# A change to a kernel

A Trainium2 kernel in raw Bass. Each change is traced through the code before it is run; then its result is given, and at the end why.

## The inputs

The reference program's inputs, by name, type and shape:

~~~text
L0_attn_x: float32 [4, 1024, 128]
L0_attn_wq: float32 [1, 128, 128]
L0_attn_wk: float32 [1, 128, 128]
L0_attn_wv: float32 [1, 128, 128]
L0_attn_wo: float32 [1, 128, 128]
L0_ffn_gate_weight: float32 [8, 128]
L0_ffn_W1: float32 [8, 128, 512]
L0_ffn_b1: float32 [8, 512]
L0_ffn_W2: float32 [8, 512, 128]
L0_ffn_b2: float32 [8, 128]
L0_ffn_Ws1: float32 [128, 512]
L0_ffn_bs1: float32 [512]
L0_ffn_Ws2: float32 [512, 128]
L0_ffn_bs2: float32 [128]
~~~

## The kernel

This version passes the check below. Parts that the changes do not touch are left out, as marked.

~~~python
from contextlib import ExitStack
import concourse.bass as bass
from concourse import mybir
ALU = mybir.AluOpType
ACT = mybir.ActivationFunctionType
AX = mybir.AxisListType
F32 = mybir.dt.float32
F32R = mybir.dt.float32r
BF16 = mybir.dt.bfloat16
I32 = mybir.dt.int32
P = 128
EPS = 1e-5
# ... lines 13 to 18 left out
def moe_layer(nc, x_in, wq_in, wk_in, wv_in, wo_in, gate_in, W1_in, b1_in, W2_in, b2_in,
              Ws1_in, bs1_in, Ws2_in, bs2_in, cos_in, sin_in, out):
    B, T, D = x_in.shape
    E, _, F = W1_in.shape
    assert D == P and F % P == 0 and T % 512 == 0
    TB = T // P
    NT = B * TB
    S = B * T
    NF = F // P
    K_TOP = 2 * S
    CH = 512
    NC = S // CH
# ... lines 31 to 37 stand in the diff
    NROWS = ROWS_GW + E
    with ExitStack() as ctx:
        def sb(name, shape, dt):
            return ctx.enter_context(nc.sbuf_tensor(name, shape, dt))
        def pb(name, shape, dt):
            return ctx.enter_context(nc.psum_tensor(name, shape, dt))
        def sem(name):
            return ctx.enter_context(nc.semaphore(name))
        ident = sb("ident", [P, P], F32)
# ... lines 47 to 50 left out
        pick_b = sb("pick_b", [P, E, P], BF16)
        costab = sb("costab", [P, T], F32)
        sintab = sb("sintab", [P, T], F32)
# ... lines 54 to 57 left out
        cols = sb("cols", [P, NROWS], F32)
        gw_hi = sb("gw_hi", [P, P], F32R)
        gw_lo = sb("gw_lo", [P, P], F32R)
        x2 = sb("x2", [P, NT, D], F32)
        xn = sb("xn", [P, TB, D], F32)
        xn2 = sb("xn2", [P, TB, D], F32)
        xnT = sb("xnT", [P, T], F32)
        q = sb("q", [P, T], F32)
        k = sb("k", [P, T], F32)
        v = sb("v", [P, TB, D], F32)
        prob = sb("prob", [P, 2, T], F32)
# ... lines 69 to 78 left out
        nw = sb("nw", [P, 3, NT], F32)
        nwi = sb("nwi", [P, NT], I32)
        xT_hi = sb("xT_hi", [P, S], F32R)
        xT_lo = sb("xT_lo", [P, S], F32R)
        lg = sb("lg", [P, E, NT], F32)
        ra = sb("ra", [P, E, NT], F32)
        rb = sb("rb", [P, E, NT], F32)
# ... lines 86 to 93 stand in the diff
        eq_b = sb("eq_b", [P, E * NT], BF16)
        zeros = sb("zeros", [P, E * NT], F32)
        g_parts = sb("g_parts", [P, NT, 3, E], BF16)
        gT = sb("gT", [P, S], BF16)
        lgT = sb("lgT", [P, T], F32)
        w_raw = sb("w_raw", [P, 2, 2 * F], F32)
        w_hi = sb("w_hi", [P, 2, 2 * F], F32R)
        w_lo = sb("w_lo", [P, 2, 2 * F], F32R)
        h = [prob[:].rearrange("p a (f c) -> p (a f) c", c=CH), probT[:].rearrange("p a (f t) c -> p (a f) (t c)", f=2)]
        h_hi = sb("h_hi", [P, 2, NF, CH], F32R)
        h_lo = sb("h_lo", [P, 2, NF, CH], F32R)
        bias_now = sb("bias_now", [P, 2, NF], F32)
        gate_bc = sb("gate_bc", [P, 2, CH], F32)
        nothing_v = sb("nothing_v", [P, 1], F32)
        gated = sb("gated", [P, 2, CH], F32)
        outT = sb("outT", [P, S], F32)
        q_cos, q_sin, k_cos, k_sin = (outT[:, n * T:(n + 1) * T] for n in range(4))
        big = [pb(f"big{i}", [P, 1024], F32) for i in range(2)]
        turn = [pb(f"turn{i}", [P, 512], F32) for i in range(2)]
        summ = [pb(f"summ{i}", [P, 512], F32) for i in range(2)]
        hbank = [big[f // 2][:, (f % 2) * 512:(f % 2) * 512 + 512] for f in range(NF)]
# ... lines 115 to 121 left out
        s_xn2 = sem("normed2_ready")
        s_xnp = sem("normed1_turned")
        s_xnT = sem("normed1_turned_copied")
        s_xn2p = sem("normed2_turned")
        s_proj = sem("projection_summed")
        s_vp = sem("values_summed")
        s_lgp = sem("logits_summed")
# ... lines 129 to 138 left out
        s_hi2 = sem("normed2_hi_ready")
        s_lo2 = sem("normed2_lo_ready")
        s_lg = sem("logits_copied")
# ... lines 142 to 146 left out
        s_wlo = sem("expert_weights_lo_ready")
        s_bias = sem("expert_bias_copied")
        s_h = sem("hidden_chunk_summed")
        s_gelu = sem("gelu_chunk_ready")
        s_hp = sem("hidden_hi_ready")
        s_hilo = sem("hidden_split_ready")
        s_y = sem("expert_step_summed")
        s_gbank = sem("gate_rows_spread")
        s_gbc = sem("gate_rows_copied")
        s_gated = sem("expert_step_gated")
        s_acc = sem("expert_step_added")
        s_cnt = sem("count_ready")
        s_tot = sem("count_summed")
# ... lines 160 to 169 left out
        def _(sp):
            sp.dma_start(x2[:, 0:TB, :], x_in[0, :, :].rearrange("(t p) d -> p t d", p=P)).then_inc(s_x, 16)
            sp.dma_start(x2[:, TB:NT, :],
                         x_in[1:B, :, :].rearrange("b (t p) d -> p (b t) d", p=P)).then_inc(s_xr, 16)
# ... lines 174 to 176 left out
            def w1_of(e):
                return W1_in[bass.ds(e, 1), :, :].rearrange("a d f -> d (a f)")
            def w2_of(e):
                return W2_in[bass.ds(e, 1), :, :].rearrange("a (c p) d -> p (a c) d", p=P)
# ... lines 181 to 183 left out
            with nc.sync.Fori(0, E // 2 - 1) as ep:
                for par in range(2):
                    sp.wait_ge(s_wlo, ep * 2 + (par + 2))
                    load_expert(par, w1_of(ep * 2 + (par + 1)), w2_of(ep * 2 + (par + 1)))
            sp.wait_ge(s_wlo, E)
            load_expert(0, w1_of(E - 1), w2_of(E - 1))
            for b in range(B):
# ... lines 191 to 193 left out
            sp.wait_ge(s_out, 16 * B)
        @block.gpsimd
        def _(pool):
            g = nc.gpsimd
            n = [0]
            def then(ins):
                n[0] += 1
                ins.then_inc(s_pool0, 1)
                pool.wait_ge(s_pool0, n[0])
            then(g.memset(ident[:], 0.0))
            then(g.affine_select(out=ident[:], in_=ident[:], compare_op=ALU.not_equal, fill=1.0, base=0,
                                 pattern=[[-1, P]], channel_multiplier=1))
            g.tensor_copy(ident_b[:], ident[:]).then_inc(s_const, 1)
            then(g.memset(mask_b[:], 0.0))
            g.affine_select(out=mask_b[:], in_=mask_b[:], compare_op=ALU.is_ge, fill=MASKED, base=0,
# ... lines 209 to 211 left out
            g.affine_select(out=before_b[:], in_=before_b[:], compare_op=ALU.is_ge, fill=1.0, base=0,
                            pattern=[[-1, P]], channel_multiplier=1).then_inc(s_const, 1)
            then(g.memset(pick_b[:], 0.0))
            for part in range(3):
                then(g.affine_select(out=pick_b[:], in_=pick_b[:], compare_op=ALU.not_equal, fill=1.0,
                                     base=-part * E, pattern=[[-1, E], [0, P]], channel_multiplier=1))
            g.memset(gw_hi[:].bitcast(F32), 0.0).then_inc(s_const, 1)
            g.memset(gw_lo[:].bitcast(F32), 0.0).then_inc(s_const, 1)
            g.memset(gT[:].bitcast(F32), 0.0).then_inc(s_const, 1)
            g.memset(gate_bc[:, 1, :], 1.0).then_inc(s_const, 1)
            g.memset(zeros[:], 0.0).then_inc(s_const, 1)
            def add_query(b):
                pool.wait_ge(s_rot, b * 4 + 2)
                g.tensor_tensor(q[:], q_cos, q_sin, ALU.add).then_inc(s_qk, 1)
            add_query(0)
            with nc.gpsimd.Fori(0, B - 1) as b:
                pool.wait_ge(s_s, b * TB + TB)
                add_query(b + 1)
            pool.wait_ge(s_qk, 2 * B)
            for half in range(2):
                g.memset(outT[:, half * (S // 2):(half + 1) * (S // 2)], 0.0).then_inc(s_acc, 1)
            def split_weights(par, n_whi):
                pool.wait_ge(s_whi, n_whi)
                g.tensor_tensor(w_lo[:, par, :], w_raw[:, par, :], w_hi[:, par, :].bitcast(F32),
                                ALU.subtract).then_inc(s_wlo, 1)
            def accumulate(done, c, par):
# ... lines 238 to 249 stand in the diff
                if split:
                    split_weights(1 - par, e + 2)
                with nc.gpsimd.Fori(1, NC // 2) as cp:
                    for j in range(2):
                        accumulate(e * NC + (cp * 2 + j), cp * 2 + j, j)
            with nc.gpsimd.Fori(0, E // 2 - 1) as ep:
                expert(ep * 2 + 1, 1, True)
                expert(ep * 2 + 2, 0, True)
            expert(E - 1, 1, True)
            expert(E, 0, False)
        @block.scalar
        def _(act):
# ... lines 262 to 270 left out
            act.dma_start(rows[ROWS_B1:ROWS_B1 + NF, :], bs1_in.rearrange("(c p) -> c p", p=P)).then_inc(s_w, 16)
            act.dma_start(rows[ROWS_B1 + NF:ROWS_B2, :], b1_in.rearrange("e (c p) -> (e c) p", p=P)).then_inc(s_w, 16)
# ... lines 273 to 280 left out
            a.copy(wvo[:, 1, :], turn[0][:, 0:P]).then_inc(s_act0, 1)
            act.wait_ge(s_pe0, 2)
            a.copy(cols[:], turn[1][:, 0:NROWS]).then_inc(s_act0, 1)
            act.wait_ge(s_act0, 3)
            act.wait_ge(s_const, 6)
            a.copy(gw_hi[:, 0:E], cols[:, ROWS_GW:NROWS]).then_inc(s_act0, 1)
            act.wait_ge(s_pe0, 3)
            a.copy(wp[:], turn[0][:, 0:P]).then_inc(s_act0, 1)
            def split_weights(par, n_raw):
                act.wait_ge(s_raw, n_raw)
                a.copy(w_hi[:, par, :], w_raw[:, par, :]).then_inc(s_whi, 1)
            def turn_copy(b):
                act.wait_ge(s_xnp, b + 1)
                a.copy(xnT[:], big[1][:]).then_inc(s_xnT, 1)
            def hi_copy(b):
                act.wait_ge(s_xn2p, b + 1)
                a.copy(xT_hi[:, bass.ds(b * T, T)], big[1][:]).then_inc(s_hi2, 1)
            def logits_copy(b):
                act.wait_ge(s_lgp, b + 1)
                a.copy(lgT[:], big[1][:]).then_inc(s_lg, 1)
            def exps(b, n):
                i = ORDER[n]
                act.wait_ge(s_max, b * TB + (n + 1))
                a.activation(prob[:, n % 2, 0:(i + 1) * P], big[0][:, 0:(i + 1) * P], ACT.Exp,
                             bias=neg_max[:, i:i + 1], accum_out=row_sum[:, i:i + 1]).then_inc(s_prob, 1)
            def batch(b, post, prep):
                exps(b, 0)
                act.wait_ge(s_vp, b + 1)
                a.copy(v[:].rearrange("p t d -> p (t d)"), big[1][:]).then_inc(s_v, 1)
                used = 0
                for n in range(TB):
# ... lines 312 to 314 left out
                    for lo in range(0, i + 1, 4):
                        m = min(4, i + 1 - lo)
                        act.wait_ge(s_turn, b * TURNS + (used + 1))
                        a.copy(probT[:, n % 2, lo:lo + m, :].rearrange("p t c -> p (t c)"),
                               turn[used % 2][:, 0:m * P]).then_inc(s_probT, 1)
                        used += 1
                    if n + 1 < TB:
                        exps(b, n + 1)
                    if n == 0 and prep:
                        turn_copy(b + 1)
                    if n == 1 and post:
# ... lines 326 to 369 stand in the diff
            expert(E, 0, False)
        @block.tensor
        def _(pe):
            t = nc.tensor
            pe.wait_ge(s_const, 9)
            pe.wait_ge(s_w, 15 * 16)
            t.transpose(turn[0][:, 0:P], wvo[:, 0, :], ident[:]).then_inc(s_pe0, 1)
            t.transpose(turn[1][:, 0:NROWS], rows[:], ident[0:NROWS, 0:NROWS]).then_inc(s_pe0, 1)
# ... lines 378 to 380 left out
            def turn_normed(b):
                for i in range(TB):
                    pe.wait_ge(s_xn, b * TB + (i + 1))
                    m = t.transpose(big[1][:, i * P:(i + 1) * P], xn[:, i, :], ident[:])
                m.then_inc(s_xnp, 1)
            def turn_normed2(b):
                for i in range(TB):
                    pe.wait_ge(s_xn2, b * TB + (i + 1))
                    m = t.transpose(big[1][:, i * P:(i + 1) * P], xn2[:, i, :], ident[:])
                m.then_inc(s_xn2p, 1)
            def project(w, slot):
                for c in range(T // 512):
# ... lines 393 to 399 left out
                m.then_inc(s_vp, 1)
            def logits(b):
                for c in range(T // 512):
                    at = bass.ds(b * T + c * 512, 512)
                    for n, (gg, xx) in enumerate(((gw_hi, xT_hi), (gw_hi, xT_lo), (gw_lo, xT_hi))):
                        m = t.matmul(big[1][:, c * 512:(c + 1) * 512], gg[:], xx[:, at],
# ... lines 406 to 412 stand in the diff
                m.then_inc(s_lgT, 1)
            def scores(b, n):
                i = ORDER[n]
                for c in range(0, (i + 1) * P, 512):
                    m = min(512, (i + 1) * P - c)
                    t.matmul(big[0][:, c:c + m], q[:, i * P:(i + 1) * P], k[:, c:c + m],
# ... lines 419 to 421 left out
            def batch(b, post, prep):
                pe.wait_ge(s_qk, b * 2 + 2)
                scores(b, 0)
                values()
                used = 0
                for n in range(TB):
                    i = ORDER[n]
                    pe.wait_ge(s_prob, b * TB + (n + 1))
                    first = used
                    for lo in range(0, i + 1, 4):
                        if used >= 2:
                            pe.wait_ge(s_probT, b * TURNS + (used - 1))
                        for j in range(lo, min(lo + 4, i + 1)):
                            m = t.transpose(turn[used % 2][:, (j - lo) * P:(j - lo + 1) * P],
                                            prob[:, n % 2, j * P:(j + 1) * P], ident[:])
                        m.then_inc(s_turn, 1)
                        used += 1
                    if n + 1 < TB:
                        scores(b, n + 1)
# ... lines 441 to 444 left out
                    for j in range(i + 1):
                        if j % 4 == 0:
                            pe.wait_ge(s_probT, b * TURNS + (first + j // 4 + 1))
                        m = t.matmul(summ[n % 2][:, 0:P], probT[:, n % 2, j, :], v[:, j, :],
                                     start=(j == 0), stop=(j == i))
                    m.then_inc(s_att, 1)
                    if n == 0 and prep:
                        turn_normed(b + 1)
                    if n == 1 and post:
                        if prep:
                            pe.wait_ge(s_xnT, b + 2)
                        turn_normed2(b - 1)
                    if 2 <= n < 6 and prep:
                        if n == 2:
                            pe.wait_ge(s_xnT, b + 2)
                            if post:
                                pe.wait_ge(s_lo2, b)
                        else:
                            pe.wait_ge(s_rot, b * 4 + (n + 2))
                        project(n - 2, 1)
                    if n == 6 and post:
                        pe.wait_ge(s_hi2, b)
                        pe.wait_ge(s_lo2, b)
                        if prep:
                            pe.wait_ge(s_rot, b * 4 + 8)
# ... lines 470 to 475 stand in the diff
            project(0, 0)
            project(1, 1)
            pe.wait_ge(s_rot, 1)
            project(2, 0)
            pe.wait_ge(s_rot, 2)
            project(3, 1)
            batch(0, False, True)
# ... lines 483 to 493 stand in the diff
                return m
            def hidden(c, s, w, f, first=False):
                if not first:
                    pe.wait_ge(s_gelu, s * NF + (f + 1 - NF))
                at = bass.ds(c * CH, CH)
                split_products(hbank[f], w, f * P, (xT_hi[:, at], xT_lo[:, at]), True, True).then_inc(s_h, 1)
            def output(s, w, par, f):
                if f % 2 == 0:
                    pe.wait_ge(s_hilo, s * 2 + (f // 2 + 1))
                m = split_products(turn[par][:], w, F + f * P, (h_hi[:, par, f, :], h_lo[:, par, f, :]),
                                   f == 0, f == NF - 1)
                if f == NF - 1:
                    m.then_inc(s_y, 1)
# ... lines 507 to 539 stand in the diff
                    pe.wait_ge(s_gTc, n - 1)
                for i in range(NT // 4):
# ... lines 542 to 553 stand in the diff
                pe.wait_ge(s_wlo, e + 1)
                position(e, 0, e * NC, w, 0, 1 - w)
                position(e, 1, e * NC + 1, w, 1, w)
# ... lines 557 to 563 stand in the diff
                output(NE * NC - 1, 0, 1, f)
            for b in range(B):
                if b == 0:
                    pe.wait_ge(s_gelu, NE * NC * NF)
                pe.wait_ge(s_acc, 2 + NC * E + 2 * (b + 1))
                if b >= 2:
                    pe.wait_ge(s_res, b - 1)
                for i in range(TB):
                    m = t.transpose(big[b % 2][:, i * P:(i + 1) * P],
                                    outT[:, (b * TB + i) * P:(b * TB + i + 1) * P], ident[:])
                m.then_inc(s_fin, 1)
        @block.vector
        def _(dve):
            vec = nc.vector
            class Chain:
                def __init__(self, base):
                    self.base, self.n = base, 0
                def then(self, ins):
                    self.n += 1
                    ins.then_inc(s_dve, 1)
                    dve.wait_ge(s_dve, self.base + self.n)
            start = Chain(0)
# ... lines 586 to 592 stand in the diff
            def tile_of(b, i):
                return x2[:, bass.ds(b * TB + i, 1), :].rearrange("p a d -> p (a d)")
            NEWTON = 3 + 3 * 3
            def inverse_root(out, var, n, chain):
                w, y, z = nw[:, 0, 0:n], nw[:, 1, 0:n], nw[:, 2, 0:n]
                chain.then(vec.tensor_scalar(w, var, EPS, None, ALU.add))
                chain.then(vec.tensor_scalar(nwi[:, 0:n], w.bitcast(I32), 1, None, ALU.logical_shift_right))
                chain.then(vec.tensor_scalar(y.bitcast(I32), nwi[:, 0:n], -1.0, float(RSQRT_MAGIC), ALU.mult, ALU.add))
                for r in range(3):
                    chain.then(vec.tensor_tensor(z, y, w, ALU.mult))
                    chain.then(vec.scalar_tensor_tensor(z, z, -0.5, y, ALU.mult, ALU.mult))
                    if r < 2:
                        chain.then(vec.scalar_tensor_tensor(y, z, 1.5, y, ALU.add, ALU.mult))
                return vec.scalar_tensor_tensor(out, z, 1.5, y, ALU.add, ALU.mult)
# ... lines 607 to 613 left out
            def rotate(j, slot, n):
                dve.wait_ge(s_proj, n)
                vec.tensor_tensor((q_cos, q_sin, k_cos, k_sin)[j], big[slot][:], (costab, sintab)[j % 2][:],
                                  ALU.mult).then_inc(s_rot, 1)
            def add_key(b):
                dve.wait_ge(s_rot, b * 4 + 4)
                vec.tensor_tensor(k[:], k_cos, k_sin, ALU.add).then_inc(s_qk, 1)
# ... lines 621 to 630 left out
            def scale1(b):
                for i in range(TB):
                    vec.tensor_scalar(xn[:, i, :], tile_of(b, i), mv[:, bass.ds(b * TB + i, 1), 0],
                                      inv1[:, bass.ds(b * TB + i, 1)], ALU.subtract, ALU.mult).then_inc(s_xn, 1)
            def scale2(b):
                for i in range(TB):
                    vec.tensor_scalar(xn2[:, i, :], tile_of(b, i), mv2[:, i, 0:1], inv2[:, i:i + 1],
                                      ALU.subtract, ALU.mult).then_inc(s_xn2, 1)
            def low_part(b):
                dve.wait_ge(s_xn2p, b + 1)
                dve.wait_ge(s_hi2, b + 1)
                at = bass.ds(b * T, T)
                vec.tensor_tensor(xT_lo[:, at], big[1][:], xT_hi[:, at].bitcast(F32), ALU.subtract).then_inc(s_lo2, 1)
            def logits_by_token(b):
                dve.wait_ge(s_lgT, b + 1)
                vec.tensor_copy(lg[:, :, bass.ds(b * TB, TB)],
                                summ[0][:, 256:256 + TB * E].rearrange("p (t e) -> p e t", e=E)).then_inc(s_lgc, 1)
            def batch(b, post, prep, chain):
                row_max(b, 0)
                if prep:
                    dve.wait_ge(s_xnp, b + 1)
                    scale1(b + 1)
                if post:
# ... lines 654 to 667 stand in the diff
                    if n:
                        dve.wait_ge(s_x2, b * TB + n)
                    dve.wait_ge(s_prob, b * TB + (n + 1))
                    chain.then(vec.reciprocal(row_inv[:, i:i + 1], row_sum[:, i:i + 1]))
                    dve.wait_ge(s_att, b * TB + (n + 1))
                    vec.scalar_tensor_tensor(tile_of(b, i), summ[n % 2][:, 0:P], row_inv[:, i:i + 1],
                                             tile_of(b, i), ALU.mult, ALU.add).then_inc(s_x2, 1)
# ... lines 675 to 680 left out
                if post:
                    logits_by_token(b - 1)
# ... lines 683 to 688 left out
            for j in range(4):
                rotate(j, j % 2, j + 1)
# ... lines 691 to 694 left out
            LINKS = 1 + NEWTON + TB + 1
            first = start.n
            with nc.vector.Fori(1, B - 1) as b:
                chain = Chain((b - 1) * LINKS + first)
                batch(b, True, True, chain)
                assert chain.n == LINKS, chain.n
            chain = Chain(first + LINKS * (B - 2))
# ... lines 702 to 716 stand in the diff
            def gate(s, e, par, slot):
                dve.wait_ge(s_y, s + 1)
                dve.wait_ge(s_acc, s + 1)
# ... lines 720 to 729 stand in the diff
                return v_.unsqueeze(1).to_broadcast([P, E, NT])
            chain.then(vec.tensor_reduce(rs[:, 0, :], lg[:].rearrange(by_token), AX.X, ALU.max))
            chain.then(vec.tensor_tensor(ra[:], lg[:], spread(rs[:, 0, :]), ALU.subtract))
            chain.then(vec.tensor_scalar(ra[:], ra[:], -100.0, None, ALU.max))
            chain.then(vec.tensor_scalar(rb[:], ra[:], LOG2E, ROUND, ALU.mult, ALU.add))
            chain.then(vec.tensor_scalar(rb[:], rb[:], ROUND, -127.0, ALU.subtract, ALU.max))
            chain.then(vec.tensor_scalar(pow2[:], rb[:], 127.0, 8388608.0, ALU.add, ALU.mult))
            chain.then(vec.scalar_tensor_tensor(ra[:], rb[:], -LN2_HI, ra[:], ALU.mult, ALU.add))
            chain.then(vec.scalar_tensor_tensor(ra[:], rb[:], -LN2_LO, ra[:], ALU.mult, ALU.add))
            fact = [1.0, 1.0, 2.0, 6.0, 24.0, 120.0, 720.0, 5040.0]
            chain.then(vec.tensor_scalar(rb[:], ra[:], 1.0 / fact[7], None, ALU.mult))
            for d in range(6, 0, -1):
                chain.then(vec.scalar_tensor_tensor(rb[:], rb[:], 1.0 / fact[d], ra[:], ALU.add, ALU.mult))
            chain.then(vec.scalar_tensor_tensor(rb[:], rb[:], 1.0, pow2[:].bitcast(F32), ALU.add, ALU.mult))
            chain.then(vec.tensor_reduce(rs[:, 0, :], rb[:].rearrange(by_token), AX.X, ALU.add))
            chain.then(vec.reciprocal(rs[:, 1, :], rs[:, 0, :]))
# ... lines 746 to 781 stand in the diff
            chain.then(vec.tensor_tensor_scan(ra_, inside, zeros[:], 0.0, ALU.add, ALU.add))
            chain.then(vec.tensor_tensor(ra_, ra_, inside, ALU.subtract))
            chain.then(vec.tensor_tensor(ra_, ra_, before, ALU.add))
            chain.then(vec.tensor_copy(count_f[:, 0:1], summ[1][:, 0:1]))
            chain.then(vec.tensor_scalar(ra_, ra_, count_f[:, 0:1], float(K_TOP), ALU.add, ALU.is_lt))
            chain.then(vec.tensor_tensor(ra_, ra_, eq_b[:], ALU.mult))
            chain.then(vec.scalar_tensor_tensor(ra_, scores, limit, ra_, ALU.is_gt, ALU.add))
            chain.then(vec.tensor_tensor(ra_, ra_, scores, ALU.mult))
            part = [g_parts[:, :, n, :].rearrange("p t e -> p e t") for n in range(3)]
            chain.then(vec.tensor_copy(part[0], ra[:]))
            chain.then(vec.tensor_tensor(rb[:], ra[:], part[0], ALU.subtract))
# ... lines 793 to 798 stand in the diff
                                    summ[n % 2][0:3 * E, :].bitcast(BF16))
# ... lines 800 to 822 stand in the diff
            gate(NE * NC - 1, E, 1, 1)
            for b in range(B):
                dve.wait_ge(s_fin, b + 1)
                o = x2[:, b * TB:(b + 1) * TB, :].rearrange("p t d -> p (t d)")
                vec.tensor_tensor(o, o, big[b % 2][:], ALU.add).then_inc(s_res, 1)
def rotation_tables(T, D, base=10000.0):
    import numpy as np
    half = D // 2
    freqs = np.power(np.float32(base), -np.arange(half, dtype=np.float32) / np.float32(half)).astype(np.float32)
    angles = (freqs[:, None] * np.arange(T, dtype=np.float32)[None, :]).astype(np.float32)
# ... lines 833 to 836 left out
def kernel(**inputs):
# ... lines 838 to 842 left out
    B, T, D = arrays['L0_attn_x'].shape
    arrays['cos'], arrays['sin'] = rotation_tables(T, D)
    args = [nc.dram_tensor(name, a.shape, mybir.dt.from_np(a.dtype), kind="ExternalInput").ap()
            for name, a in arrays.items()]
    args.append(nc.dram_tensor("out", (B, T, D), F32, kind="ExternalOutput").ap())
# ... lines 848 to 850 left out
~~~

## The check

Each version is built for the chip and then run in the instruction-level simulator with its race detector on. The run must end, and the outputs must be finite and agree with the reference within bounds. A version can fail by a data race, a semaphore race, a deadlock, NaN or inf, wrong values, a read of memory that it has not written, or a refusal by the build. The simulator fills memory that was never written with NaN and refuses most reads of bytes that still belong to an earlier tile.

## Change 1, to the kernel above

~~~diff
--- before.py
+++ after.py
@@ -31,7 +31,10 @@
     NE = E + 1
     QK_SCALE = 1.0 / D
     NBIT = 30
-    assert NC == 8 and E % 2 == 0 and TB == 8 and NBIT == 5 * (NC - 2)
+    BITS = 6
+    LEAD = 3
+    EARLY = NC + 2
+    assert NC == 8 and E % 2 == 0 and TB == 8 and NBIT == BITS * (NC - LEAD)
     ORDER = [TB - 1 - n // 2 if n % 2 == 0 else n // 2 for n in range(TB)]
     TURNS = sum((i + 4) // 4 for i in range(TB))
     ROWS_B1, ROWS_B2, ROWS_GW = 0, NE * NF, NE * NF + NE
@@ -86,8 +89,8 @@
         pow2 = sb("pow2", [P, E, NT], I32)
         rs = sb("rs", [P, 2, NT], F32)
         bit = sb("bit", [P, 32], I32)
-        found = sb("found", [P, 1], I32)
         cand = sb("cand", [P, 1], I32)
+        cand_next = sb("cand_next", [P, 1], I32)
         flag = sb("flag", [P, 1], I32)
         count_b = sb("count_b", [P, 1], BF16)
         count_f = sb("count_f", [P, 2], F32)
@@ -238,12 +241,24 @@
                 pool.wait_ge(s_gated, done + 1)
                 o = outT[:, bass.ds(c * CH, CH)]
                 g.tensor_tensor(o, o, gated[:, par, :], ALU.add).then_inc(s_acc, 1)
+            def lo_parts(s, par):
+                for half in range(2):
+                    pool.wait_ge(s_gelu, s * NF + (2 * half + 2))
+                    fs = slice(2 * half, 2 * half + 2)
+                    g.tensor_tensor(h_lo[:, par, fs, :], h[par][:, fs, :], h_hi[:, par, fs, :].bitcast(F32),
+                                    ALU.subtract).then_inc(s_hilo, 1)
             split_weights(0, 1)
+            lo_parts(0, 0)
+            lo_parts(1, 1)
             split_weights(1, 2)
             pool.wait_ge(s_acc, 2)
-            with nc.gpsimd.Fori(0, NC // 2) as cp:
+            with nc.gpsimd.Fori(1, NC // 2) as cp:
                 for j in range(2):
-                    accumulate(cp * 2 + j, cp * 2 + j, j)
+                    lo_parts(cp * 2 + j, j)
+                    accumulate(cp * 2 + (j - 2), cp * 2 + (j - 2), j)
+            for s in (NC, NC + 1):
+                lo_parts(s, s % 2)
+                accumulate(s - 2, s - 2, s % 2)
             def expert(e, par, split):
                 for j in range(2):
                     accumulate(e * NC + j, j, j)
@@ -326,44 +341,75 @@
                         hi_copy(b - 1)
                     if n == 6 and post:
                         logits_copy(b - 1)
+                    if n == 3 and not prep:
+                        split_weights(0, 32)
             turn_copy(0)
             batch(0, False, True)
             with nc.scalar.Fori(1, B - 1) as b:
                 batch(b, True, True)
             batch(B - 1, True, False)
-            hi_copy(B - 1)
-            logits_copy(B - 1)
-            split_weights(0, 32)
-            split_weights(1, 64)
-            def position(s, par, bias, gates, after=True):
+            def gelu_twice(s, par, bias, fs=range(NF), after=True):
+                for f in fs:
+                    if after:
+                        act.wait_ge(s_hilo, s * 2 + (f // 2 - 3))
+                    act.wait_ge(s_h, s * NF + (f + 1))
+                    a.activation(h[par][:, f, :], hbank[f], ACT.Gelu_apprx_tanh, bias=bias[:, f:f + 1])
+                    a.activation(h_hi[:, par, f, :], hbank[f], ACT.Gelu_apprx_tanh,
+                                 bias=bias[:, f:f + 1]).then_inc(s_gelu, 1)
+            def gate_copy(s, par):
+                act.wait_ge(s_gbank, s + (1 - NC))
+                act.wait_ge(s_gated, s - 1)
+                a.copy(gate_bc[:, par, :], summ[0][:]).then_inc(s_gbc, 1)
+            def position(s, par, bias):
                 for f in range(NF):
                     act.wait_ge(s_h, s * NF + (f + 1))
-                    if after:
-                        act.wait_ge(s_hilo, s * 2 + (f // 2 - 3))
+                    act.wait_ge(s_hilo, s * 2 + (f // 2 - 3))
                     a.activation(h[par][:, f, :], hbank[f], ACT.Gelu_apprx_tanh,
                                  bias=bias[:, f:f + 1]).then_inc(s_gelu, 1)
-                if gates:
-                    act.wait_ge(s_gbank, s + (1 - NC))
-                    act.wait_ge(s_gated, s - 1)
-                    a.copy(gate_bc[:, par, :], summ[0][:]).then_inc(s_gbc, 1)
-            position(0, 0, cols[:, 0:NF], False, after=False)
-            position(1, 1, cols[:, 0:NF], False, after=False)
+                gate_copy(s, par)
+            shared_bias = cols[:, 0:NF]
+            gelu_twice(0, 0, shared_bias, after=False)
+            gelu_twice(1, 1, shared_bias, range(0, 2), after=False)
+            for c in range(2):
+                act.wait_ge(s_xn2p, B + c)
+                at = (B - 1) * T + c * 512
+                a.copy(xT_hi[:, at:at + 512], summ[c][:]).then_inc(s_hi2, 1)
+            gelu_twice(1, 1, shared_bias, range(2, 4), after=False)
+            for c in range(2):
+                act.wait_ge(s_lgp, B + c)
+                a.copy(lgT[:, c * 512:(c + 1) * 512], summ[c][:]).then_inc(s_lg, 1)
+            gelu_twice(2, 0, shared_bias)
+            split_weights(1, 64)
+            with nc.scalar.Fori(0, (NC - LEAD) // 2) as r:
+                for j in range(2):
+                    gelu_twice(r * 2 + (LEAD + j), (LEAD + j) % 2, shared_bias)
+            gelu_twice(NC - 1, 1, shared_bias)
+            bias = bias_now[:, 1, :]
+            a.copy(bias, cols[:, NF:2 * NF]).then_inc(s_bias, 1)
+            act.wait_ge(s_bias, 1)
+            gelu_twice(NC, 0, bias)
+            gelu_twice(NC + 1, 1, bias)
+            gate_copy(NC, 0)
+            gate_copy(NC + 1, 1)
+            act.wait_ge(s_y, NC)
+            split_weights(0, 96)
             with nc.scalar.Fori(1, NC // 2) as cp:
                 for j in range(2):
-                    position(cp * 2 + j, j, cols[:, 0:NF], False)
+                    position(cp * 2 + (NC + j), j, bias)
             def expert(e, par, split):
                 bias = bias_now[:, par, :]
                 a.copy(bias, cols[:, bass.ds(e * NF, NF)]).then_inc(s_bias, 1)
                 act.wait_ge(s_bias, e)
-                position(e * NC, 0, bias, True)
-                position(e * NC + 1, 1, bias, True)
+                position(e * NC, 0, bias)
+                position(e * NC + 1, 1, bias)
                 if split:
                     act.wait_ge(s_y, e * NC)
                     split_weights(1 - par, e * 32 + 64)
                 with nc.scalar.Fori(1, NC // 2) as cp:
                     for j in range(2):
-                        position(e * NC + (cp * 2 + j), j, bias, True)
-            with nc.scalar.Fori(0, E // 2 - 1) as ep:
+                        position(e * NC + (cp * 2 + j), j, bias)
+            expert(2, 0, True)
+            with nc.scalar.Fori(1, E // 2 - 1) as ep:
                 expert(ep * 2 + 1, 1, True)
                 expert(ep * 2 + 2, 0, True)
             expert(E - 1, 1, True)
@@ -406,7 +452,6 @@
                                      start=(n == 0), stop=(n == 2))
                 m.then_inc(s_lgp, 1)
             def turn_logits(b):
-                pe.wait_ge(s_lg, b + 1)
                 for i in range(TB):
                     m = t.matmul(summ[0][:, 256 + i * E:256 + (i + 1) * E], lgT[:, i * P:(i + 1) * P],
                                  ident[:, 0:E], start=True, stop=True)
@@ -470,6 +515,7 @@
                         logits(b - 1)
                 if post:
                     pe.wait_ge(s_x2, b * TB + (TB - 1))
+                    pe.wait_ge(s_lg, b)
                     turn_logits(b - 1)
             turn_normed(0)
             pe.wait_ge(s_xnT, 1)
@@ -483,11 +529,6 @@
             with nc.tensor.Fori(1, B - 1) as b:
                 batch(b, True, True)
             batch(B - 1, True, False)
-            turn_normed2(B - 1)
-            pe.wait_ge(s_hi2, B)
-            pe.wait_ge(s_lo2, B)
-            logits(B - 1)
-            turn_logits(B - 1)
             def split_products(out_ap, w, at, xs, first, last):
                 for n, (ww, xx) in enumerate(((w_hi, xs[0]), (w_hi, xs[1]), (w_lo, xs[0]))):
                     m = t.matmul(out_ap, ww[:, w, at:at + P], xx, start=(first and n == 0), stop=(last and n == 2))
@@ -507,33 +548,63 @@
             pe.wait_ge(s_wlo, 1)
             for f in range(NF):
                 hidden(0, 0, 0, f, first=True)
+            for f in range(NF):
+                hidden(1, 1, 0, f)
+            for i in range(TB):
+                pe.wait_ge(s_xn2, (B - 1) * TB + (i + 1))
+                m = t.transpose(summ[i // 4][:, (i % 4) * P:(i % 4 + 1) * P], xn2[:, i, :], ident[:])
+                if i % 4 == 3:
+                    m.then_inc(s_xn2p, 1)
+            for f in range(NF):
+                output(0, 0, 0, f)
+            for c in range(2):
+                pe.wait_ge(s_hi2, B + c)
+                pe.wait_ge(s_lo2, B + c)
+                at = slice((B - 1) * T + c * 512, (B - 1) * T + (c + 1) * 512)
+                for n, (gg, xx) in enumerate(((gw_hi, xT_hi), (gw_hi, xT_lo), (gw_lo, xT_hi))):
+                    m = t.matmul(summ[c][:], gg[:], xx[:, at], start=(n == 0), stop=(n == 2))
+                m.then_inc(s_lgp, 1)
+            for f in range(NF):
+                hidden(2, 2, 0, f)
+            pe.wait_ge(s_lg, B + 1)
+            turn_logits(B - 1)
+            for f in range(NF):
+                output(1, 0, 1, f)
             def count(n):
                 pe.wait_ge(s_cnt, n)
                 t.matmul(summ[1][:, 0:1], ones_b[:], count_b[:], start=True, stop=True).then_inc(s_tot, 1)
-            with nc.tensor.Fori(0, NBIT // 10) as r:
+            def search(s, n, par):
+                hidden(s, s, 0, 0)
+                count(n + 1)
+                hidden(s, s, 0, 1)
+                count(n + 2)
+                hidden(s, s, 0, 2)
+                hidden(s, s, 0, 3)
+                count(n + 3)
+                pe.wait_ge(s_gated, s - 2)
+                output(s - 1, 0, 1 - par, 0)
+                count(n + 4)
+                output(s - 1, 0, 1 - par, 1)
+                count(n + 5)
+                output(s - 1, 0, 1 - par, 2)
+                output(s - 1, 0, 1 - par, 3)
+                count(n + 6)
+            with nc.tensor.Fori(0, (NC - LEAD) // 2) as r:
                 for j in range(2):
-                    s, par = r * 2 + (1 + j), (1 + j) % 2
-                    n = r * 10 + 5 * j
-                    hidden(s, s, 0, 0)
-                    count(n + 1)
-                    for f in range(1, NF):
-                        hidden(s, s, 0, f)
-                    count(n + 2)
-                    output(s - 1, 0, 1 - par, 0)
-                    output(s - 1, 0, 1 - par, 1)
-                    count(n + 3)
-                    output(s - 1, 0, 1 - par, 2)
-                    count(n + 4)
-                    output(s - 1, 0, 1 - par, 3)
-                    count(n + 5)
+                    search(r * 2 + (LEAD + j), r * (2 * BITS) + j * BITS, (LEAD + j) % 2)
+            search(NC - 1, NBIT - BITS, 1)
+            pe.wait_ge(s_wlo, 2)
             for f in range(NF):
-                hidden(NC - 1, NC - 1, 0, f)
-            for f in range(NF):
-                output(NC - 2, 0, 0, f)
+                hidden(0, NC, 1, f)
             count(NBIT + 1)
             pe.wait_ge(s_cnt, NBIT + 2)
             t.matmul(summ[0][:, 0:E * NT], before_b[:], eq_b[:], start=True, stop=True)
             t.matmul(summ[0][:, E * NT:2 * E * NT], ones_b[:], eq_b[:], start=True, stop=True).then_inc(s_tot, 1)
+            pe.wait_ge(s_gated, NC - 2)
+            for f in range(NF):
+                output(NC - 1, 0, 1, f)
+            for f in range(NF):
+                hidden(1, NC + 1, 1, f)
             pe.wait_ge(s_gp, 1)
             for n in range(4):
                 if n >= 2:
@@ -542,12 +613,20 @@
                     m = t.transpose(summ[n % 2][0:3 * E, :].bitcast(BF16)[:, i * P:(i + 1) * P],
                                     g_parts[:, n * (NT // 4) + i, :, :].rearrange("p a e -> p (a e)"), ident_b[:])
                 m.then_inc(s_gt, 1)
+            def spread_gates(e, c, s):
+                pe.wait_ge(s_gbc, s + (1 - NC))
+                t.matmul(summ[0][:], pick_b[:, bass.ds(e - 1, 1), :].rearrange("p a m -> p (a m)"),
+                         gT[:, bass.ds(c * CH, CH)], start=True, stop=True).then_inc(s_gbank, 1)
+            spread_gates(1, 0, NC)
+            pe.wait_ge(s_gated, NC - 1)
+            for f in range(NF):
+                output(NC, 1, 0, f)
+            spread_gates(1, 1, NC + 1)
+            pe.wait_ge(s_gated, NC)
             def position(e, c, s, w, par, w_before):
                 for f in range(NF):
                     hidden(c, s, w, f)
-                pe.wait_ge(s_gbc, s + (1 - NC))
-                t.matmul(summ[0][:], pick_b[:, bass.ds(e - 1, 1), :].rearrange("p a m -> p (a m)"),
-                         gT[:, bass.ds(c * CH, CH)], start=True, stop=True).then_inc(s_gbank, 1)
+                spread_gates(e, c, s)
                 for f in range(NF):
                     output(s - 1, w_before, 1 - par, f)
             def expert(e, w):
@@ -557,7 +636,11 @@
                 with nc.tensor.Fori(1, NC // 2) as cp:
                     for j in range(2):
                         position(e, cp * 2 + j, e * NC + (cp * 2 + j), w, j, w)
-            with nc.tensor.Fori(0, E // 2) as ep:
+            with nc.tensor.Fori(1, NC // 2) as cp:
+                for j in range(2):
+                    position(1, cp * 2 + j, cp * 2 + (NC + j), 1, j, 1)
+            expert(2, 0)
+            with nc.tensor.Fori(1, E // 2) as ep:
                 expert(ep * 2 + 1, 1)
                 expert(ep * 2 + 2, 0)
             for f in range(NF):
@@ -586,7 +669,8 @@
             for n in range(NBIT):
                 m = vec.memset(bit[:, n:n + 1], 1 << (NBIT - 1 - n))
             start.then(m)
-            start.then(vec.memset(found[:], 0))
+            vec.memset(bit[:, NBIT:NBIT + 1], 0)
+            start.then(vec.memset(cand[:], 1 << (NBIT - 1)))
             dve.wait_ge(s_act0, 4)
             vec.tensor_tensor(gw_lo[:, 0:E], cols[:, ROWS_GW:NROWS], gw_hi[:, 0:E].bitcast(F32),
                               ALU.subtract).then_inc(s_gw, 1)
@@ -654,14 +738,14 @@
                     statistics2(b - 1, chain)
                 for n in range(TB):
                     i = ORDER[n]
+                    if n == 2 and post:
+                        low_part(b - 1)
+                    if 3 <= n < 7 and prep:
+                        rotate(n - 3, 1, b * 4 + (4 + n - 2))
                     if n + 1 < TB:
                         row_max(b, n + 1)
                     if n == 0 and post:
                         scale2(b - 1)
-                    if n == 2 and post:
-                        low_part(b - 1)
-                    if 3 <= n < 7 and prep:
-                        rotate(n - 3, 1, b * 4 + (4 + n - 2))
                     if n == 7 and prep:
                         dve.wait_ge(s_s, b * TB + TB)
                         add_key(b + 1)
@@ -702,15 +786,18 @@
             batch(B - 1, True, False, chain)
             statistics2(B - 1, chain)
             scale2(B - 1)
-            low_part(B - 1)
-            logits_by_token(B - 1)
+            for c in range(2):
+                dve.wait_ge(s_xn2p, B + c)
+                dve.wait_ge(s_hi2, B + c)
+                at = slice((B - 1) * T + c * 512, (B - 1) * T + (c + 1) * 512)
+                vec.tensor_tensor(xT_lo[:, at], summ[c][:], xT_hi[:, at].bitcast(F32), ALU.subtract).then_inc(s_lo2, 1)
             base = chain.base + chain.n
             def hi_part(s, par, half):
                 dve.wait_ge(s_gelu, s * NF + (2 * half + 2))
                 fs = slice(2 * half, 2 * half + 2)
                 vec.tensor_copy(h_hi[:, par, fs, :], h[par][:, fs, :]).then_inc(s_hp, 1)
             def lo_part(s, par, half):
-                dve.wait_ge(s_hp, s * 2 + (half + 1))
+                dve.wait_ge(s_hp, s * 2 + (half + 1 - 2 * EARLY))
                 fs = slice(2 * half, 2 * half + 2)
                 vec.tensor_tensor(h_lo[:, par, fs, :], h[par][:, fs, :], h_hi[:, par, fs, :].bitcast(F32),
                                   ALU.subtract).then_inc(s_hilo, 1)
@@ -720,10 +807,8 @@
                 vec.scalar_tensor_tensor(gated[:, par, :], turn[par][:], cols[:, bass.ds(ROWS_B2 + e, 1)],
                                          gate_bc[:, slot, :], ALU.add, ALU.mult).then_inc(s_gated, 1)
             chain = Chain(base)
-            hi_part(0, 0, 0)
-            hi_part(0, 0, 1)
-            lo_part(0, 0, 0)
-            lo_part(0, 0, 1)
+            gate(0, 0, 0, 1)
+            logits_by_token(B - 1)
             dve.wait_ge(s_lgc, B)
             by_token = "p e t -> p t e"
             def spread(v_):
@@ -746,36 +831,28 @@
             chain.then(vec.tensor_tensor(lg[:], rb[:], spread(rs[:, 1, :]), ALU.mult))
             flat = "p e t -> p (e t)"
             scores, ra_ = lg[:].rearrange(flat), ra[:].rearrange(flat)
-            def bit_try(n, chain):
-                b_n = bit[:, bass.ds(n, 1)]
-                chain.then(vec.tensor_tensor(cand[:], found[:], b_n, ALU.bitwise_or))
-                vec.tensor_scalar(ra_, scores, cand[:].bitcast(F32), None, ALU.is_ge, ALU.add,
-                                  accum_out=count_b[:]).then_inc(s_cnt, 1)
-            def bit_keep(n, chain):
-                dve.wait_ge(s_tot, n + 1)
-                chain.then(vec.tensor_scalar(flag[:], summ[1][:, 0:1], float(K_TOP), bit[:, bass.ds(n, 1)],
-                                             ALU.is_ge, ALU.mult))
-                chain.then(vec.tensor_tensor(found[:], found[:], flag[:], ALU.bitwise_or))
+            def search(s, n0, par, chain):
+                for n in range(BITS):
+                    vec.tensor_scalar(ra_, scores, cand[:].bitcast(F32), None, ALU.is_ge, ALU.add,
+                                      accum_out=count_b[:]).then_inc(s_cnt, 1)
+                    vec.tensor_tensor(cand_next[:], cand[:], bit[:, bass.ds(n0 + (n + 1), 1)], ALU.bitwise_or)
+                    if n == 1:
+                        gate(s - 2, 0, par, 1)
+                    dve.wait_ge(s_tot, n0 + (n + 1))
+                    chain.then(vec.tensor_scalar(flag[:], summ[1][:, 0:1], float(K_TOP), bit[:, bass.ds(n0 + n, 1)],
+                                                 ALU.is_lt, ALU.mult))
+                    chain.then(vec.tensor_tensor(cand[:], cand_next[:], flag[:], ALU.bitwise_xor))
             base += chain.n
-            with nc.vector.Fori(0, NBIT // 10) as r:
-                chain = Chain(r * 30 + base)
+            with nc.vector.Fori(0, (NC - LEAD) // 2) as r:
+                chain = Chain(r * (4 * BITS) + base)
                 for j in range(2):
-                    s, par = r * 2 + (1 + j), (1 + j) % 2
-                    for n, work in enumerate((hi_part, lo_part, hi_part, lo_part, None)):
-                        bit_try(r * 10 + (5 * j + n), chain)
-                        if work:
-                            work(s, par, n // 2)
-                        else:
-                            gate(s - 1, 0, 1 - par, 1)
-                        bit_keep(r * 10 + (5 * j + n), chain)
-                assert chain.n == 30
-            chain = Chain(base + 3 * NBIT)
-            limit = found[:].bitcast(F32)
+                    search(r * 2 + (LEAD + j), r * (2 * BITS) + j * BITS, (LEAD + j) % 2, chain)
+                assert chain.n == 4 * BITS
+            chain = Chain(base + 4 * BITS * ((NC - LEAD) // 2))
+            search(NC - 1, NBIT - BITS, 1, chain)
+            limit = cand[:].bitcast(F32)
             vec.tensor_scalar(ra_, scores, limit, None, ALU.is_gt, ALU.add, accum_out=count_b[:]).then_inc(s_cnt, 1)
             vec.tensor_scalar(eq_b[:], scores, limit, None, ALU.is_equal).then_inc(s_cnt, 1)
-            for half in range(2):
-                hi_part(NC - 1, 1, half)
-                lo_part(NC - 1, 1, half)
             gate(NC - 2, 0, 0, 1)
             dve.wait_ge(s_tot, NBIT + 2)
             before, inside = summ[0][:, 0:E * NT], summ[0][:, E * NT:2 * E * NT]
@@ -793,6 +870,7 @@
             chain.then(vec.tensor_copy(part[1], rb[:]))
             chain.then(vec.tensor_tensor(ra[:], rb[:], part[1], ALU.subtract))
             vec.tensor_copy(part[2], ra[:]).then_inc(s_gp, 1)
+            gate(NC - 1, 0, 1, 1)
             for n in range(4):
                 dve.wait_ge(s_gt, n + 1)
                 m = vec.tensor_copy(gT[0:3 * E, n * (S // 4):(n + 1) * (S // 4)],
@@ -800,23 +878,26 @@
                 m.then_inc(s_gTc, 1)
             dve.wait_ge(s_gTc, 4)
             vec.tensor_copy(count_f[:, 1:2], count_f[:, 0:1]).then_inc(s_gbc, 1)
-            def position(e, s, par, first):
+            def position(e_before, s, par):
                 for half in range(2):
                     hi_part(s, par, half)
                     lo_part(s, par, half)
-                if not first:
-                    dve.wait_ge(s_gbc, s + (1 - NC))
-                    gate(s - 1, e, 1 - par, 1 - par)
-                else:
-                    dve.wait_ge(s_gbc, s + (1 - NC))
-                    gate(s - 1, e - 1, 1 - par, 1 - par)
+                dve.wait_ge(s_gbc, s + (1 - NC))
+                gate(s - 1, e_before, 1 - par, 1 - par)
+            dve.wait_ge(s_gbc, 2)
+            gate(NC, 1, 0, 0)
+            dve.wait_ge(s_hilo, 2 * EARLY)
+            with nc.vector.Fori(1, NC // 2) as cp:
+                for j in range(2):
+                    position(1, cp * 2 + (NC + j), j)
             def expert(e):
-                position(e, e * NC, 0, True)
-                position(e, e * NC + 1, 1, False)
+                position(e - 1, e * NC, 0)
+                position(e, e * NC + 1, 1)
                 with nc.vector.Fori(1, NC // 2) as cp:
                     for j in range(2):
-                        position(e, e * NC + (cp * 2 + j), j, False)
-            with nc.vector.Fori(0, E // 2) as ep:
+                        position(e, e * NC + (cp * 2 + j), j)
+            expert(2)
+            with nc.vector.Fori(1, E // 2) as ep:
                 expert(ep * 2 + 1)
                 expert(ep * 2 + 2)
             dve.wait_ge(s_gbc, NE * NC + (1 - NC))
~~~

### Trace

1. The hunks, in order.
- Constants: BITS=6, LEAD=3, EARLY=10, and NBIT=30=6*(8-3).
- Buffers: `found` goes, and `cand_next` [P,1] int32 comes.
- Pool: `lo_parts` on h, h_hi, h_lo and s_hilo; accumulation runs two steps late.
- ACT: `split_weights(0,32)` moves into the last batch; `gelu_twice`, `gate_copy`, half copies from summ, and expert 1 peeled.
- PE: the s_lg wait moves; last-batch transposes and logits go to summ[0] and summ[1]; `search`; first expert steps moved early.
- DVE start: bit column 30 and `cand` initialised.
- DVE batch: `low_part` and `rotate` go before `row_max`.
- DVE tail: halved low part, shifted s_hp, new search, `gate` moved, `position` re-signed, loops from 1.
With E=8, NC=8 and TB=8, T=1024 and B=4 (the x tile and chunk counts agree).

2. Space and legality. `cand_next` replaces `found`, so growth is zero. `lo_parts` takes h, h_hi and h_lo, all SBUF; the Trainium skill's PSUM page bars GpSimd only from PSUM. Writing f32r from Pool matches `w_lo`; from ACT it matches `w_hi`.

3. DVE batch reorder: can it deadlock? At n=2, `low_part(b-1)` waits s_xn2p and s_hi2 before `row_max(b,3)`. PE issues `turn_normed2(b-1)` at n=1, after `scores(b,2)`. ACT runs `hi_copy` after `exps(b,2)`, which needs only `row_max(b,2)` from DVE n=1. `scale2(b-1)` was at n=0. At n=3, `rotate(0,1,b*4+5)` waits for `project(0)`, PE's end of n=2, which needs s_lo2>=b from the n=2 `low_part`. At n=6, `rotate(3)` waits for the project of PE n=5. PE's wait `s_rot >= b*4+8` at n=6 comes after `scores(b,7)`, whose score buffer was freed by exps 6. No cycle.

4. The s_lg wait. In the batch `pe.wait_ge(s_lg, b)` replaces `b+1` with argument b-1: the same value. For the last batch, `pe.wait_ge(s_lg, B + 1)` covers both half copies. Before `hidden(0,...)`, s_lg>=B-1 has released big[1]; big[0] was released by s_prob of n=7.

5. Last batch through summ. Transposes i=0..3 go to summ[0] and 4..7 to summ[1], each after s_xn2>=24+i+1. `scale2(B-1)` follows `logits_by_token(B-2)` and all attention reads of summ on the DVE, so both banks are free. s_xn2p goes 3 to 4 and 5; ACT waits B+c=4,5. s_hi2 goes 4,5; DVE waits for both before reading summ[c], so ACT and DVE never share that bank. PE overwrites summ[c] only after s_hi2 and s_lo2 >= B+c. s_lgp 4,5 feed the lgT halves, and s_lg reaches 5. The lgT reader `turn_logits(B-2)` is earlier on PE than s_lgp=4. `turn_logits(B-1)` raises s_lgT to B, as DVE expects.

6. Aliases: h[0] is prob and h[1] is probT. ACT writes them after s_h>=1 and s_h>=5. PE matmuls complete in program order by the skill's PSUM page, so all earlier prob and probT reads are finished.

7. `gelu_twice`: one increment after two activations. Does s_gelu cover the first write? The skill's PSUM page gives ScalarE's queue as strict FIFO, and the increment sits on the later instruction; the bit memsets under one increment rely on the same kind of order on DVE. Reuse at s=2, f=0: s_hilo>=4-3=1 covers Pool's lo(0) half 0; s_h>=9 follows `output(0)` on PE, so h_hi[0] is no longer read. At s=6: s_hilo>=9 is lo(4) half 0, and hidden(6) follows output(4). At s=9: s_hilo>=15 is lo(7) half 0, and hidden(9) follows output(7). h_lo writes sit behind s_gelu of the same step, so they are also behind output(s-2).

8. Start of the pipeline for deadlock. ACT does gelu(0), half of gelu(1), the hi copies, the rest of gelu(1), the logits copies, then gelu(2). PE does hidden 0, hidden 1 (needs s_gelu 1..4), transposes, output(0) (s_hilo 1,2 from Pool), logits, hidden 2 (s_gelu 5..8), turn_logits, output(1). Pool's `split_weights(1,2)` waits s_whi=2, which follows gelu(2); gelu(2) needs only s_hilo 1,2. Each item is fed by earlier ones.

9. Search, s=3: DVE raises s_cnt=1, PE count(1), s_tot=1. At n=1 `gate(1,0,1,1)` needs s_y>=2 (output(1)) and s_acc>=2 (memsets). PE's `wait_ge(s_gated, 1)` before output(2) covers gate(0), the last reader of turn[0]. Middle s=5: gate(3) needs s_y>=4 and s_acc>=4, that is accumulate(1), which Pool runs after lo(3). Last s=7: n0=24, gate(5), s_gated>=5 before output(6). Pool order lo(2),acc(0),...,lo(7),acc(5) never puts a needed lo behind a later gate.

10. Search values. cand starts at 1<<29. `cand_next = cand | bit[n+1]`; flag = bit[n] if count < K_TOP; XOR removes that bit. At n=29 bit[30] is 0, written by the new memset before the chained `cand` memset; `bit` has 32 columns. Is `cand_next` complete at the XOR? It precedes the flag instruction on the FIFO DVE, and the chain waits for flag; hence yes. The next `cand_next` write follows the waited XOR. Chain links: 2 per bit, 12 per step, 24=4*BITS per trip, two trips 48, matching `base + 4*BITS*2`.

11. After search. count(31) and the two summ[0] matmuls use s_cnt 31,32 and give s_tot 31,32. The `before`/`inside` reads finish before s_gp, and PE transposes wait s_gp. gate(6) needs s_acc>=7 (accumulate(4)); gate(7) needs s_y>=8, and output(7) is issued before PE waits s_gp, so no cycle. Output(7) is guarded by s_gated>=6, gate(5). Is bias_now[1] written in time? s_bias 1 is waited; expert(2) then waits 2.

12. Gate rows. s_gbc=1 from DVE follows the last summ read. spread(8), gate_copy(8) into slot 0; gate_copy(9) overwrites slot 1 only after s_gated>=8, which is gate(7), slot 1's last reader. output(8) waits s_gated>=7, gate(6), turn[0]. For s=11, spread waits s_gbc>=4, gate_copy(10), which waited s_gated>=9, so turn[0] is free for output(10).

13. Handover of s_hilo. Pool gives 10*2=20; DVE waits `s_hilo >= 2 * EARLY` before its own. lo_part(10) waits s_hp>=20+1-20=1, correct. Two engines raise this semaphore, but never unordered.

14. Weights. ACT's `split_weights(0,96)` waits s_y>=8, so hidden(<=7) and output(7) have finished with slot 0. SP's third load follows s_wlo=2, already reached. Pool expert(1) waits s_whi=3. Expert loops: ACT 2, then 3..6, then 7, 8; PE and DVE 2, then 3..8. Final s_gelu is 72*4, as waited. How the first two loads order s_raw is in a left-out line; the waits 32 and 64 are unchanged.

15. Weighing. No hunk leaves an unordered access, cycle or wrong count. The riskiest new access is ACT writing h_hi directly while PE may still read it; `act.wait_ge(s_h, s * NF + (f + 1))`, with hidden(s) behind output(s-2) on PE, closes it. The remaining risk lies in unseen lines. The forecast is a pass.

Verdict before the run: it passes the check (chance of passing: 86 in 100).

### Result

The version passed the check.

## Why change 1 passed

A near version failed with a semaphore race:

~~~text
SemaphoreRace: DVE (I-4999) increments semaphore 137:hidden_split_ready from 20 to 21 and is not ordered after PE (I-2831)'s wait for it >= 19, which can be met by Pool (I-235) (incremented it to 19) and also by this update: on hardware the wait may pass after either.
~~~

From that version to this one:

~~~diff
--- before.py
+++ after.py
@@ -887,4 +887,5 @@
             dve.wait_ge(s_gbc, 2)
             gate(NC, 1, 0, 0)
+            dve.wait_ge(s_hilo, 2 * EARLY)
             with nc.vector.Fori(1, NC // 2) as cp:
                 for j in range(2):
~~~

`s_hilo` ("hidden_split_ready") now has two incrementing engines. Pool's `lo_parts` covers steps 0 to 9 and brings it to 20; DVE's `lo_part` starts at step 10. PE's `output(9)` waits `s * 2 + (f // 2 + 1)` = 19 for the first half of `h_lo`.

Without the added line, DVE's first `lo_part` is tied to Pool only up to 18. `gate(NC, 1, 0, 0)` needs `s_y` 9, hence `output(8)` and its waits for 17 and 18, and `s_acc` 9, which Pool raises before `lo_parts(9)`. `hi_part(10)` needs `s_gelu` 42, and ACT's waits for those two chunks ask `s_hilo` only for 17. So DVE's increment could stand in for a missing Pool one. The near version's message says this: DVE's 20 to 21 is not ordered after PE's wait for 19, which Pool or "this update" can meet. The pairing with `lo_part` of step 10 and `output(9)` follows from these counts.

`dve.wait_ge(s_hilo, 2 * EARLY)` waits for 20, so both Pool increments of step 9 precede any from DVE, and only Pool's can meet 19. The rule, that a wait must not be open to an unordered second increment, comes from the message.

The trace in hindsight. The forecast was right, and step 13 decided it: Pool's 20 increments, DVE's wait for `2 * EARLY`, then `lo_part(10)` at `s_hp` 1. It was brief, and did not name PE's wait for 19 that the line protects. Step 15 ranked the direct ACT write of `h_hi` as riskiest; the near run points to the handover instead. E=8 in step 1 comes from the input list (the printed lines need it even, and `2 * E * NT` within 512 columns caps it at 8), and the expert loop trips and the final 72*4 of step 14 rest on it. The load order of `s_raw` rested on left-out lines. The result settles this doubt for the simulator only; a chip run is not run.

To carry over. When a change hands a counting semaphore from one engine to another part way, check that the new engine's first increment is ordered, for each wait that the old increments were to meet, after that wait or after the increments that it counted.
